# A change to a kernel

A Trainium2 kernel in raw Bass for eight cores. Each change is traced through the code before it is run; then its result is given, and at the end why.

## The inputs

From the reference program:

~~~python
kernel_name = 'mk_seq_postln_d1_jaxref_2048_a02b2d'
def setup_inputs(seed: int = 0):
    np.random.seed(seed)
    _w = jnp.asarray
    def _L0_attn_setup():
        import jax, jax.numpy as jnp
        import numpy as np
        B, S, D, H = (4, 2048, 2048, 16)
        DH = D // H
        key = jax.random.key(seed)
        ks = jax.random.split(key, 11)
        p = 0.02
        return {'x': jax.random.normal(ks[0], (B, S, D), jnp.float32), 'Wq': jax.random.normal(ks[1], (D, D), jnp.float32) * p, 'bq': jax.random.normal(ks[2], (D,), jnp.float32) * p, 'Wk': jax.random.normal(ks[3], (D, D), jnp.float32) * p, 'bk': jax.random.normal(ks[4], (D,), jnp.float32) * p, 'Wv': jax.random.normal(ks[5], (D, D), jnp.float32) * p, 'bv': jax.random.normal(ks[6], (D,), jnp.float32) * p, 'Wo': jax.random.normal(ks[7], (D, D), jnp.float32) * p, 'bo': jax.random.normal(ks[8], (D,), jnp.float32) * p, 'spiral_weight': jax.random.normal(ks[9], (H,), jnp.float32), 'helix_rotation': jax.random.normal(ks[10], (D,), jnp.float32)}
    _L0_attn_in = _L0_attn_setup()
    def _L0_ffn_setup():
        import jax, jax.numpy as jnp
        import numpy as np
        L, N, E, H, K = (2048, 8, 2048, 8192, 8)
        key = jax.random.key(seed)
        ks = jax.random.split(key, 6)
        return {'x': jax.random.normal(ks[0], (L, N, E), dtype=jnp.float32), 'proj1': jax.random.normal(ks[1], (H, E), dtype=jnp.float32) * 0.02, 'proj1_bias': jax.random.normal(ks[2], (H,), dtype=jnp.float32) * 0.02, 'proj2': jax.random.normal(ks[3], (E, H), dtype=jnp.float32) * 0.02, 'proj2_bias': jax.random.normal(ks[4], (E,), dtype=jnp.float32) * 0.02, 'gate_w': jax.random.normal(ks[5], (E, K), dtype=jnp.float32)}
    _L0_ffn_in = _L0_ffn_setup()
    _d = {
        "L0_attn_x": _L0_attn_in["x"],
        "L0_attn_Wq": _L0_attn_in["Wq"],
        "L0_attn_bq": _L0_attn_in["bq"],
        "L0_attn_Wk": _L0_attn_in["Wk"],
        "L0_attn_bk": _L0_attn_in["bk"],
        "L0_attn_Wv": _L0_attn_in["Wv"],
        "L0_attn_bv": _L0_attn_in["bv"],
        "L0_attn_Wo": _L0_attn_in["Wo"],
        "L0_attn_bo": _L0_attn_in["bo"],
        "L0_attn_spiral_weight": _L0_attn_in["spiral_weight"],
        "L0_attn_helix_rotation": _L0_attn_in["helix_rotation"],
        "L0_ffn_proj1": _L0_ffn_in["proj1"],
        "L0_ffn_proj1_bias": _L0_ffn_in["proj1_bias"],
        "L0_ffn_proj2": _L0_ffn_in["proj2"],
        "L0_ffn_proj2_bias": _L0_ffn_in["proj2_bias"],
        "L0_ffn_gate_w": _L0_ffn_in["gate_w"],
    }
    _x0 = _d["L0_attn_x"]
    _d["L0_attn_x"] = jax.random.normal(jax.random.fold_in(jax.random.key(seed), 1), (4, 2048, 2048), dtype=_x0.dtype)
    del _x0
    return _d
~~~

## The kernel

This version passes the check below. Parts that the changes do not touch are left out, as marked.

~~~python
import contextlib
import math
import numpy as np
import concourse.bass as bass
import concourse.mybir as mybir
from concourse.bass_utils import run_bass_kernel_spmd
F32 = mybir.dt.float32
BF16 = mybir.dt.bfloat16
AF = mybir.ActivationFunctionType
ALU = mybir.AluOpType
AX = mybir.AxisListType
PI = math.pi
RSQRT_DH = 1.0 / math.sqrt(128.0)
EPS = 1e-5
UNITS = [("h", 0, j) for j in range(4)]
for _c in range(8):
    if _c > 0:
        UNITS += [("h", _c, j) for j in range(1, 4)]
    if _c < 7:
        UNITS += [("h", _c + 1, 0)]
    UNITS += [("o", _c, j) for j in range(4)]
ROUNDS = []
# ... lines 23 to 28 left out
NR = len(ROUNDS)
GROUPS = [(_s, 0) for _s in range(8)] + [(_s, _e) for _s in range(8) for _e in (1, 2, 3)]
ADDS = [(_g, 2) for _g in range(0, 8, 2)]
for _g in range(8, 32, 3):
    ADDS += [(_g, 1), (_g + 1, 2)] if _g % 8 == 7 else [(_g, 2), (_g + 2, 1)]
def added(g):
    return 1 + max(i for i, (g0, _) in enumerate(ADDS) if g0 <= g)
def slot(n):
    return n if n < 4 else (n - 1) % 3 if n < 62 else n - 58
def landed(n):
    return 16 * ((n - 1) // 3 + 1) if 4 <= n < 62 else 16
def is_h(r):
    return ROUNDS[r][0] == "h"
def unit_of(r):
    return ROUNDS[r][1][0][2]
def first_round(n):
    return min(r for r in range(NR) if any(x[2] == n for x in ROUNDS[r][1]))
def final_round(n):
    return max(r for r in range(NR) if any(x[2] == n for x in ROUNDS[r][1]))
def n_h(r):
    return sum(is_h(x) for x in range(r))
def n_o(r):
    return r - n_h(r)
JOINS = {2: (0, 1), 3: (4, 5), 4: (6, 7), 5: (2,), 6: (3,)}
BANK_OF = {1: 0, 6: 0, 4: 1, 2: 1, 3: 2, 5: 2, 7: 3}
R_OFF = [16384, 18432, 10240, 12288, 6144, 8192, 0, 2048]
V_SEQ = ([(0, b) for b in range(8)] + [(1, b) for b in range(8)]
         + [(0, b) for b in range(8, 16)] + [(1, b) for b in range(8, 16)]
         + [(c, b) for c in (2, 3) for b in range(16)])
V_POS = {cb: n for n, cb in enumerate(V_SEQ)}
V_JOBS = [4, 3, 3, 2, 3, 3, 3, 3, 4, 4, 4, 4, 4, 0, 0, 0]
def jobs(h):
    return 6 + V_JOBS[h] if h < 13 else 7 if h == 13 else 5 if h == 14 else 0
def job(h, j):
    if h == 13 and j == 6:
        return "k", 15, 0
    if h == 14:
        return ("k", 15, j + 1) if j < 3 else ("q", 15, j - 3)
    if j < 4:
        return "k", h + 1, j
    if j < 6:
        return "q", h + 1, j - 4
    return ("v",) + V_SEQ[20 + sum(V_JOBS[:h]) + j - 6]
def job_ends(h, j):
    if h < 13:
        return (16 * j + 15) // jobs(h)
    return (16 * j + 15) // 8 if j < 6 else 15
def begun(h, tc):
    n = jobs(h) * tc if h < 13 else 8 * tc if h == 14 or tc < 12 else 48 + 4 * tc
    return min(n, 16 * jobs(h))
JOBS = [(h, j) for h in range(16) for j in range(jobs(h))]
JOB_BANK = {job(h, j): 6 + n % 2 for n, (h, j) in enumerate(JOBS)}
def norm_step(h):
    return 13 if h in (3, 13) else 12
def turn(h, tc):
    return 18 * h - (h > 0) + tc + (h > 0 and tc > 2) + (h < 15 and tc > norm_step(h))
def build():
    nc = bass.Bass("TRN2", target_bir_lowering=False)
    xtc = nc.dram_tensor("xtc", [16, 128, 2048], F32, kind="ExternalInput").ap()
    xn = nc.dram_tensor("xn", [1024, 2048], F32, kind="ExternalInput").ap()
    wqt = nc.dram_tensor("wqt", [16, 128, 2048], F32, kind="ExternalInput").ap()
    wkt = nc.dram_tensor("wkt", [16, 128, 2048], F32, kind="ExternalInput").ap()
    wvc = nc.dram_tensor("wvc", [16, 128, 2048], F32, kind="ExternalInput").ap()
    won = nc.dram_tensor("won", [16, 128, 2048], F32, kind="ExternalInput").ap()
    wu = nc.dram_tensor("wu", [64, 128, 4096], F32, kind="ExternalInput").ap()
    bvr = nc.dram_tensor("bvr", [1, 2048], F32, kind="ExternalInput").ap()
    bor = nc.dram_tensor("bor", [1, 2048], F32, kind="ExternalInput").ap()
    b2r = nc.dram_tensor("b2r", [1, 2048], F32, kind="ExternalInput").ap()
    b1b = nc.dram_tensor("b1b", [128, 64], F32, kind="ExternalInput").ap()
    consts = nc.dram_tensor("consts", [128, 68], F32, kind="ExternalInput").ap()
    xbo_scr = nc.dram_tensor("xbo_scr", [1024, 2048], F32, kind="Internal").ap()
    x1_scr = nc.dram_tensor("x1_scr", [1024, 2048], F32, kind="Internal").ap()
    rec_scr = nc.dram_tensor("rec_scr", [4, 256], F32, kind="Internal").ap()
    out = nc.dram_tensor("out", [1024, 2048], F32, kind="ExternalOutput").ap()
    with contextlib.ExitStack() as ctx:
        def sbuf(name, shape, dt, **kw):
            return ctx.enter_context(nc.sbuf_tensor(name, shape, dt, **kw))
        def sem(name):
            return ctx.enter_context(nc.semaphore(name))
        H = sbuf("H", [128, 65536], BF16, is_transpose_dest=True)
        X = sbuf("X", [128, 16384], BF16, is_transpose_dest=True)
        W = sbuf("W", [128, 12288], BF16)
# ... lines 111 to 139 left out
        xb = [H[:, i * 4096:(i + 1) * 4096].bitcast(F32) for i in range(3)]
        x1bf = [H[:, 40960 + i * 2048:40960 + (i + 1) * 2048] for i in range(2)]
        b2v = H[:, 28672:32768].bitcast(F32)
        Hf = H[:].bitcast(F32)
        def res(s):
            return Hf[:, R_OFF[s]:R_OFF[s] + 2048]
        def res_cells(r, anti):
            (t, ep, _), (t2, ep2, _) = ROUNDS[r][1]
            o = R_OFF[4 + t] + 512 * ep + (0 if anti else 256)
            across = 10240 + (256 if anti else -256)
            step = R_OFF[t2] - R_OFF[t] + 512 * (ep2 - ep)
            return bass.AP(Hf.tensor, Hf.offset + o, [Hf.ap[0], [across, 2], [step, 2], [1, 256]])
# ... lines 152 to 154 left out
        def raw(n):
            return w_raw[slot(n)].rearrange("p (b c) -> p b c", b=4)
        def pair_sums(n):
            return ext_a[n % 2].rearrange("p (b c) -> p b c", b=2)
        def one_sum(n):
            return ext_b[n % 2]
        w62 = [bo_bc[:].bitcast(BF16)[:, 0:3072], H[:, 40960:41984]]
        def tile_of(n, i):
            if n == 62:
                return w62[i // 6][:, half(i % 6, 512)]
            return (X[:, 0:4096] if n == 63 else w_raw[slot(n)])[:, half(i, 512)]
        def weights(n, m):
            if UNITS[n][0] == "h":
                return {1: pair_sums(n)[:, 1], 2: pair_sums(n)[:, 0], 3: raw(n)[:, 3],
                        4: raw(n)[:, 1], 5: one_sum(n), 6: raw(n)[:, 2], 7: raw(n)[:, 0]}[m]
            return {1: pair_sums(n)[:, 0], 2: raw(n)[:, 2], 3: raw(n)[:, 1], 4: raw(n)[:, 3],
                    5: raw(n)[:, 0], 6: pair_sums(n)[:, 1], 7: one_sum(n)}[m]
# ... lines 172 to 182 left out
                 H[:, 32256:32768]]
        def hid(q):
            return hid_a[q % 5].rearrange("p (b c) -> p b c", b=4)
        def hid_side(q, m):
            p = hid_p[q % 5].rearrange("p (b c) -> p b c", b=2)
            return {1: p[:, 1], 2: p[:, 0], 3: hid(q)[:, 3], 4: hid(q)[:, 0], 5: hid_s[q % 5],
                    6: hid(q)[:, 2], 7: hid(q)[:, 1]}[m]
        s4_buf = [H[:, 57344 + i * 1024:58368 + i * 1024].bitcast(F32) for i in range(2)]
        s4_third = H[:, 63488:64512].bitcast(F32)
        sc_buf = [H[:, 59392 + i * 2048:61440 + i * 2048].bitcast(F32) for i in range(2)]
        def s4(r):
            return s4_third if r == 2 else s4_buf[r % 2]
        def own_halves(s):
            x = res(s).rearrange("p (e h c) -> p e h c", h=2, c=256)
            return (x[:, :, 0], x[:, :, 1]) if s < 4 else (x[:, :, 1], x[:, :, 0])
        consts_sb = sbuf("consts_sb", [128, 68], F32)
        helix_sb, bq2_sb, bk2_sb, spiral_bc = [consts_sb[:, i * 16:(i + 1) * 16]
                                               for i in range(4)]
        pick4_sb = consts_sb[:, 64:68]
        t_a = sbuf("t_a", [128, 16], F32)
        t_b = sbuf("t_b", [128, 16], F32)
        w_sb = sbuf("w_sb", [128, 16], F32)
        cw_sb = sbuf("cw_sb", [128, 16], F32)
        sinv = sbuf("sinv", [128, 16], F32)
        cosv = sbuf("cosv", [128, 16], F32)
        qsc = sbuf("qsc", [128, 16], F32)
        bqs = sbuf("bqs", [128, 16], F32)
        bks = sbuf("bks", [128, 16], F32)
        b1_sb = sbuf("b1_sb", [128, 64], F32)
        ones_sq_sb = sbuf("ones_sq_sb", [128, 128], BF16)
        onesf_sb = sbuf("onesf_sb", [128, 128], F32)
        xpiece = [xpieces[:, i * 512:(i + 1) * 512] for i in range(2)]
        kbuf = [kbuf2[i % 2] for i in range(15)] + [xpieces[:].bitcast(BF16)]
        nmax = sbuf("nmax", [128, 2], F32)
        nsel = sbuf("nsel", [128, 8], F32)
        nbc = sbuf("nbc", [128, 2], F32)
        nprod = sbuf("nprod", [128, 1], F32)
        nroot = sbuf("nroot", [128, 1], F32)
        half_sb = sbuf("half_sb", [128, 1], F32)
        warm = sbuf("warm", [128, 1], F32)
        neg_b = sbuf("neg_b", [128, 16], F32)
        ps = ctx.enter_context(nc.psum_tensor("ps", [128, 4096], F32))
        bank = [ps[:, i * 512:(i + 1) * 512] for i in range(8)]
        pair = [ps[:, 0:1024], ps[:, 1024:2048]]
        ps_av = ps[:, 2048:3072]
        def fbank(r, i, n=1):
            o = (4 * (r % 2) + i) * 512
            return ps[:, o:o + 512 * n]
        def end_bank(g, n=1):
            o = ((4 * (NR % 2) + g) % 8) * 512
            return ps[:, o:o + 512 * n]
        def outer(r):
            o = 2048 * (r % 2)
            return ps[:, o:o + 2048].rearrange("p (b c) -> p b c", b=4)[:, 0:4:3]
        s_bias, s_late = sem("s_bias"), sem("s_late")
        s_bo = sem("s_bo")
        s_bv = [sem("s_bv0"), sem("s_bv1")]
        s_b2 = sem("s_b2")
        s_rst, s_rec = sem("s_rst"), sem("s_rec")
        s_xt = [sem(f"s_xt{i}") for i in range(8)]
        s_x = [sem(f"s_x{i}") for i in range(16)]
        s_xp = [sem("s_xp0"), sem("s_xp1")]
        s_xbo = [sem("s_xbo0"), sem("s_xbo1")]
        s_wk = [sem("s_wk0"), sem("s_wk1")]
        s_wq = sem("s_wq")
        s_wv = [sem(f"s_wv{i}") for i in range(4)]
        s_wv1 = [sem(f"s_wv1{i}") for i in range(4)]
        s_w = [sem(f"s_w{i}") for i in range(6)]
        s_wo = [sem(f"s_wo{i}") for i in range(16)]
        s_xb = [sem(f"s_xb{i}") for i in range(3)]
        s_x1w = [sem(f"s_x1w{i}") for i in range(3)]
        s_res = [sem(f"s_res{i}") for i in range(6)]
        s_out = sem("s_out")
        pe_k, pe_q, pe_v = sem("pe_k"), sem("pe_q"), sem("pe_v")
        pe_part, d_part = sem("pe_part"), sem("d_part")
        pe_nsum, pe_nall = sem("pe_nsum"), sem("pe_nall")
        pe_sc, pe_av, pe_den = sem("pe_sc"), sem("pe_av"), sem("pe_den")
        pe_wo = sem("pe_wo")
        pe_m4, pe_m3, pe_m2 = sem("pe_m4"), sem("pe_m3"), sem("pe_m2")
        pe_end = sem("pe_end")
        pe_m1, pe_m5, pe_m7 = sem("pe_m1"), sem("pe_m5"), sem("pe_m7")
        a_trig, a_k, a_q = sem("a_trig"), sem("a_k"), sem("a_q")
        a_ksq, a_qsq, a_exp = sem("a_ksq"), sem("a_qsq"), sem("a_exp")
        a_av, a_den = sem("a_av"), sem("a_den")
        a_sd1, a_x1 = sem("a_sd1"), sem("a_x1")
        a_s4, a_u, a_c, a_h = sem("a_s4"), sem("a_u"), sem("a_c"), sem("a_h")
        a_early = sem("a_early")
        a_sd2, a_out = sem("a_sd2"), sem("a_out")
        d_trig, d_const, d_v = sem("d_trig"), sem("d_const"), sem("d_v")
        d_nsel, d_nprod = sem("d_nsel"), sem("d_nprod")
        d_acc, d_hl, d_norm = sem("d_acc"), sem("d_hl"), sem("d_norm")
        d_rec = sem("d_rec")
        d_xbo, d_r1 = sem("d_xbo"), sem("d_r1")
        d_mv1, d_x1bf = sem("d_mv1"), sem("d_x1bf")
        d_xs, d_w, d_t = sem("d_xs"), sem("d_w"), sem("d_t")
        d_f, d_hs = sem("d_f"), sem("d_hs")
        d_cd, d_ab = sem("d_cd"), sem("d_ab")
        d_end = sem("d_end")
        d_mv2, d_nm2, d_out = sem("d_mv2"), sem("d_nm2"), sem("d_out")
        g_root, g_negb = sem("g_root"), sem("g_negb")
        g_b2 = sem("g_b2")
        def x_t(c, i):
            return H[:, c * 8192 + i * 512:c * 8192 + (i + 1) * 512]
        def v_blk(c, b):
            o = 32768 + (c % 2) * 8192 + b * 512
            return H[:, o:o + 512]
        def half(i, n=1024):
            return slice(i * n, (i + 1) * n)
        block = ctx.enter_context(nc.Block())
        @block.sync
        def _(e):
            e.dma_start(out=consts_sb[:], in_=consts[:]).then_inc(s_bias, 16)
            def load_bv(c):
                e.dma_start(out=bv_bc[c % 2],
                            in_=bvr[:, half(c, 512)].to_broadcast([128, 512]),
                            ).then_inc(s_bv[c % 2], 16)
            e.wait_ge(s_wv[0], 16)
            load_bv(0)
            load_bv(1)
            e.wait_ge(d_v, 18)
            e.dma_start(out=b1_sb[:], in_=b1b[:]).then_inc(s_late, 16)
            e.dma_start(out=bo_bc[:], in_=bor.to_broadcast([128, 2048]),
                        ).then_inc(s_bo, 16)
            for i in range(33):
                if i == 5:
                    e.wait_ge(d_v, 24)
                    load_bv(2)
                if i == 20:
                    e.wait_ge(d_v, 32)
                    load_bv(3)
                if i < 32:
                    if i >= 2:
                        e.wait_ge(s_xbo[i % 2], 16 * (i // 2))
                    e.dma_start(out=xpiece[i % 2],
                                in_=xn[half(i // 4, 128), half(i % 4, 512)],
                                ).then_inc(s_xp[i % 2], 16)
                if i > 0:
                    e.wait_ge(d_xbo, i)
                    e.dma_start(out=xbo_scr[half((i - 1) // 4, 128), half((i - 1) % 4, 512)],
                                in_=xpiece[(i - 1) % 2]).then_inc(s_xbo[(i - 1) % 2], 16)
            e.wait_ge(s_xbo[0], 256)
            e.wait_ge(s_xbo[1], 256)
            e.wait_ge(pe_v, 64)
            e.wait_ge(pe_q, 32)
            e.wait_ge(pe_sc, 248)
            for s in range(3):
                e.dma_start(out=xb[s],
                            in_=xbo_scr[s * 128:(s + 1) * 128, :]).then_inc(s_xb[s], 16)
            e.wait_ge(d_norm, 16)
            e.dma_start(out=b2v, in_=b2r.to_broadcast([128, 2048])).then_inc(s_b2, 16)
            x1t = X[:].rearrange("p (i c) -> p i c", c=1024)
            for s in range(8):
                e.wait_ge(d_x1bf, s + 1)
                e.dma_start_transpose(x1t[:, :, half(s, 128)], x1bf[s % 2]).then_inc(s_xt[s], 16)
                if s < 6:
                    e.wait_ge(g_b2, s + 1)
                    e.dma_start(out=x1_scr[s * 128:(s + 1) * 128, :],
                                in_=xb[s % 3]).then_inc(s_x1w[s % 3], 16)
                if s + 3 < 8:
                    e.wait_ge(s_x1w[s % 3], 16 * (s // 3 + 1))
                    e.dma_start(out=xb[s % 3],
                                in_=xbo_scr[(s + 3) * 128:(s + 4) * 128, :],
                                ).then_inc(s_xb[s % 3], 16)
            e.wait_ge(pe_wo, 32)
            for s in (0, 1, 4, 5, 2, 3):
                if s < 3:
                    e.wait_ge(s_x1w[s], 32)
                if s == 3:
                    e.wait_ge(pe_m7, final_round(3) + 1)
                e.dma_start(out=res(s), in_=x1_scr[s * 128:(s + 1) * 128, :],
                            ).then_inc(s_res[s], 16)
            def store(s, c0, c1):
                e.dma_start(out=out[s * 128:(s + 1) * 128, c0:c1],
                            in_=res(s)[:, c0:c1]).then_inc(s_out, 16)
            for s in range(7):
                e.wait_ge(a_out, s + 1)
                store(s, 0, 2048)
            e.wait_ge(d_out, 1)
            store(7, 0, 1024)
            e.wait_ge(a_out, 8)
            store(7, 1024, 2048)
            e.wait_ge(s_out, 144)
        @block.gpsimd
        def _(e):
            def load(dst, src, done):
                e.dma_start(out=dst, in_=src, max_dma_last_dim=8192).then_inc(done, 16)
            for g in range(4):
                if g == 1:
                    e.wait_ge(s_x[4], 16)
                load(H[:, half(g, 2048)], xtc[g], s_x[g])
                if g == 1:
                    e.wait_ge(s_wv1[0], 16)
                load(wslab[2 + g], wvc[g], s_wv[g])
                if g == 0:
                    e.wait_ge(s_x[0], 16)
                load(H[:, half(4 + g, 2048)], xtc[4 + g], s_x[4 + g])
                if g == 0:
                    e.wait_ge(s_wv[0], 16)
                load(wv1[g], wvc[4 + g], s_wv1[g])
            load(wk[0], wkt[0], s_wk[0])
            load(wslab[1], wqt[0], s_wq)
            for i in range(8, 16):
                load(H[:, half(i, 2048)], xtc[i], s_x[i])
            load(wk[1], wkt[1], s_wk[1])
            for h in range(16):
                if 2 <= h < 15:
                    e.wait_ge(d_rec, h - 1)
                    e.dma_start(out=rec_scr[:], in_=rec4[0:128:32, :]).then_inc(s_rst, 16)
                    e.wait_ge(s_rst, 16 * (h - 1))
                    e.dma_start(out=rec, in_=rec_scr.rearrange("a b -> (a b)").unsqueeze(0)
                                .to_broadcast([128, 1024])).then_inc(s_rec, 16)
                if h < 15:
                    if h < 14:
                        e.wait_ge(pe_k, 4 * (h + 1))
                        load(wk[h % 2], wkt[h + 2], s_wk[h % 2])
                    e.wait_ge(pe_q, 2 * (h + 1))
                    load(wslab[1], wqt[h + 1], s_wq)
                e.wait_ge(d_nprod, h + 1)
                e.tensor_tensor(nroot[:], nprod[:], half_sb[:], ALU.pow).then_inc(g_root, 1)
                e.wait_ge(g_root, h + 1)
                e.tensor_single_scalar(neg_b[:, h:h + 1], nroot[:], -1.0,
                                       ALU.mult).then_inc(g_negb, 1)
                if h == 1:
                    e.wait_ge(pe_v, 24)
                    for g in range(4):
                        load(wslab[2 + g], wvc[8 + g], s_wv[g])
                if h == 9:
                    e.wait_ge(pe_v, 48)
                    for g in range(4):
                        load(wslab[2 + g], wvc[12 + g], s_wv[g])
                if h == 12:
                    e.wait_ge(pe_av, 192)
                    for d in range(4):
                        load(wo_sb[d], won[d], s_wo[d])
                if h == 13:
                    e.wait_ge(pe_v, 64)
                    for d in range(4, 8):
                        load(wo_sb[d], won[d], s_wo[d])
                if h == 14:
                    e.wait_ge(pe_k, 64)
                    for d in range(8, 14):
                        load(wo_sb[d], won[d], s_wo[d])
            e.wait_ge(pe_q, 32)
            for d in range(14, 16):
                load(wo_sb[d], won[d], s_wo[d])
            def load_unit(n):
                if n == 62:
                    load(w62[0], wu[n, :, 0:3072], s_w[4])
                    load(w62[1], wu[n, :, 3072:4096], s_w[4])
                else:
                    load(X[:, 0:4096] if n == 63 else w_raw[slot(n)], wu[n], s_w[slot(n)])
            load_unit(1)
            e.wait_ge(pe_av, 256)
            load_unit(0)
            e.wait_ge(d_v, 64)
            e.wait_ge(pe_den, 16)
            load_unit(2)
            def add_b2(s):
                e.wait_ge(a_x1, s + 1)
                e.tensor_tensor(xb[s % 3], xb[s % 3], b2v, ALU.add).then_inc(g_b2, 1)
            e.wait_ge(s_b2, 16)
            for s in range(7):
                add_b2(s)
            e.wait_ge(pe_wo, 32)
            load_unit(3)
            add_b2(7)
            for n in range(4, 64):
                e.wait_ge(pe_m7, final_round(n - 4 if n < 7 or n > 61 else n - 3) + 1)
                load_unit(n)
        @block.tensor
        def _(t):
            def k_mm(h, c, i, b):
                return t.matmul(bank[b], wk[h % 2][:, half(i, 128)], x_t(c, i),
                                start=(i == 0), stop=(i == 15))
            def q_mm(c, i, b):
                return t.matmul(bank[b], wslab[1][:, half(i, 128)], x_t(c, i),
                                start=(i == 0), stop=(i == 15))
            def v_mm(c, blk, i, b, i0=0, i1=16):
                w = wv1[i // 4] if c == 1 else wslab[2 + i // 4]
                return t.matmul(bank[b], x_t(blk // 4, i)[:, half(blk % 4, 128)],
                                w[:, half(i % 4, 512)],
                                start=(i == i0), stop=(i == i1 - 1))
            def norm_sums(h, dst):
                t.wait_ge(a_ksq, 2 * (h + 1))
                t.wait_ge(a_qsq, 2 * (h + 1))
                for c in range(4):
                    t.matmul(dst[32 * c:32 * c + 32, 0:512], ones_sq_sb[:, 0:32],
                             hl[:, half(c, 512)], start=True, stop=True)
                for c in range(4):
                    ins = t.matmul(dst[32 * c:32 * c + 32, 512:768],
                                   ones_sq_sb[:, 0:32], sq_q[:, half(c, 256)],
                                   start=True, stop=True)
                ins.then_inc(pe_nsum, 1)
            def norm_all(h, dst):
                t.wait_ge(d_nsel, h + 1)
                t.matmul(dst[:, 0:8], onesf_sb[:], nsel[:], start=True,
                         stop=True).then_inc(pe_nall, 1)
            t.wait_ge(s_x[0], 16)
            for _ in range(6):
                t.matmul(bank[7], H[:, half(0, 128)], H[:, half(0, 512)], start=True, stop=True)
            for g in range(4):
                for a in range(16):
                    c, blk = V_SEQ[a]
                    if a == 0:
                        t.wait_ge(s_x[g], 16)
                        t.wait_ge(s_wv[g], 16)
                    if a == 4:
                        t.wait_ge(s_x[4 + g], 16)
                    if a == 8:
                        t.wait_ge(s_wv1[g], 16)
                    if g == 3 and a >= 8:
                        t.wait_ge(d_v, a - 7)
                    elif g > 0 or a >= 8:
                        t.wait_ge(d_part, 16 * g + a - 7)
                    for i in range(4 * g, 4 * g + 4):
                        ins = v_mm(c, blk, i, a % 8, 4 * g, 4 * g + 4)
                    ins.then_inc(pe_v if g == 3 else pe_part, 1)
            def k_job(c, b):
                for i in range(16):
                    if i % 4 == 0:
                        t.wait_ge(s_x[4 * c + i // 4], 16)
                    ins = k_mm(0, c, i, b)
                ins.then_inc(pe_k, 1)
            def q_job(c, b):
                for i in range(16):
                    ins = q_mm(c, i, b)
                ins.then_inc(pe_q, 1)
            def v_job(blk, b, i0=0, i1=16):
                for i in range(i0, i1):
                    ins = v_mm(0, blk, i, b)
                if i1 == 16:
                    ins.then_inc(pe_v, 1)
# ... lines 515 to 572 left out
            def fill(h, u0, u1):
                for u in range(u0, u1):
                    filler(h, u)
            def p_v(n):
                h, tc = divmod(n, 16)
                t.wait_ge(a_exp, n + 1)
                if tc == 0 and h > 0:
                    t.wait_ge(a_av, h)
                if h % 4 == 0 and tc in (0, 12, 13, 14, 15):
                    t.wait_ge(d_v, V_POS[h // 4, max(11, tc)] + 1)
                for sc in range(2):
                    ins = t.matmul(bank[4 + sc], v_blk(h // 4, tc)[:, half(h % 4, 128)],
                                   pbuf[n % 3][:, half(sc, 512)],
                                   start=(tc == 0), stop=(tc == 15))
                ins.then_inc(pe_av, 1)
# ... lines 588 to 603 left out
            def wo_ready(d):
                t.wait_ge(s_wo[d], 16)
                t.wait_ge(d_norm, d + 1)
            def wo_mm(s, d, c):
                ins = t.matmul(bank[s * 4 + c], pool_a[d][:, half(s, 128)],
                               wo_sb[d][:, half(c, 512)], start=(d == 0), stop=(d == 15))
                if d == 15:
                    ins.then_inc(pe_wo, 1)
            def wo_fill(d):
                wo_ready(d)
                for c in (2, 3):
                    wo_mm(1, d, c)
# ... lines 616 to 715 left out
                        ins = t.matmul(dst[:, half(k, 256)], hid_side(q + kp, m)[:, half(tp, 128)],
                                       weights(n, m)[:, half(kp, 256)],
                                       start=fresh and kp == 0 and k == 0, stop=True,
                                       skip_group_check=True)
                return ins
            def m4(r):
                if r < 2:
                    t.wait_ge(d_r1, 26 + 4 * r)
                elif is_h(r - 2):
                    t.wait_ge(a_h, 2 * n_h(r - 2) + 1)
                else:
                    t.wait_ge(d_ab, n_o(r - 2) + 1)
                if r == 2:
                    t.wait_ge(s_w[2], 16)
                else:
                    t.wait_ge(d_w, unit_of(r) + 1)
                if not is_h(r):
                    t.wait_ge(a_h, 8 * UNITS[unit_of(r)][1] + 8)
                product(r, 4).then_inc(pe_m4, 1)
            def m3(r):
                if r < 2:
                    t.wait_ge(d_r1, 25 + 4 * r)
                elif is_h(r - 2):
                    t.wait_ge(a_h, 2 * n_h(r - 2) + 2)
                if r == 2:
                    t.wait_ge(d_w, 3)
                product(r, 3).then_inc(pe_m3, 1)
            def m1(r):
                if not is_h(r):
                    t.wait_ge(d_hs, 4 * UNITS[unit_of(r)][1] + 4)
                t.wait_ge(d_t, r + 1)
                product(r, 1).then_inc(pe_m1, 1)
            def m2(r):
                if not is_h(r):
                    t.wait_ge(d_hs, 4 * UNITS[unit_of(r)][1] + 4)
                t.wait_ge(a_s4, r + 1)
                product(r, 2).then_inc(pe_m2, 1)
            def m5(r):
                product(r, 5).then_inc(pe_m5, 1)
            def m67(r):
                t.wait_ge(a_u, r + 1)
                product(r, 6)
                product(r, 7).then_inc(pe_m7, 1)
            t.wait_ge(d_xs, 1)
            m4(0)
            m4(1)
            for s in range(4):
                t.wait_ge(s_xt[s], 16)
            m2(0)
            m2(1)
            t.wait_ge(a_early, 1)
            t.wait_ge(s_w[2], 16)
            product(2, 4).then_inc(pe_m4, 1)
            t.wait_ge(d_xs, 2)
            m3(0)
            m3(1)
            t.wait_ge(d_xs, 3)
            m1(0)
            for s in range(4, 8):
                t.wait_ge(s_xt[s], 16)
            m5(0)
            t.wait_ge(d_xs, 5)
            m67(0)
            m1(1)
            m5(1)
            for r in range(2, NR):
                if is_h(r - 1):
                    m67(r - 1)
                if r > 2:
                    m4(r)
                m3(r)
                if is_h(r - 1):
                    m2(r)
                    m1(r)
                else:
                    m67(r - 1)
                    m1(r)
                    m2(r)
                m5(r)
            m67(NR - 1)
            def group(g, k0, k1):
                s, e = GROUPS[g]
                for k in range(k0, k1):
                    h = hid(28 + k // 2)[:, ((3, 1) if s < 4 else (2, 0))[k % 2]]
                    ins = t.matmul(end_bank(g), h[:, half(s % 4, 128)], tile_of(60 + e, k),
                                   start=(k == 0), stop=(k == 7))
                return ins
            def end_wait(g):
                s, e = GROUPS[g]
                if g < 4:
                    t.wait_ge(a_h, 62)
                elif g < 8:
                    t.wait_ge(a_h, 64)
                else:
                    t.wait_ge(d_end, added(g - 8))
                t.wait_ge(s_w[slot(60 + e)], 32 if e == 2 else landed(60 + e))
            for g in range(4):
                end_wait(g)
                group(g, 0, 6)
            t.wait_ge(a_h, 64)
            for g in range(4):
                group(g, 6, 8).then_inc(pe_end, 1)
            for g in range(4, 32):
                end_wait(g)
                group(g, 0, 8).then_inc(pe_end, 1)
        @block.scalar
        def _(a):
            a.wait_ge(d_trig, 1)
            a.activation(out=sinv[:], in_=w_sb[:], func=AF.Sin)
            a.drain()
            a.activation(out=cosv[:], in_=cw_sb[:], func=AF.Sin).then_inc(a_trig, 1)
            a.activation(out=warm[:], in_=eps_sb[:], func=AF.Exp)
            a.wait_ge(d_const, 1)
            def k_out(h, c):
                a.wait_ge(pe_k, 4 * h + c + 1)
                a.activation(out=kbuf[h][:, half(c, 512)], in_=k_from(h, c),
                             func=AF.Identity, scale=sinv[:, h:h + 1],
                             bias=bks[:, h:h + 1]).then_inc(a_k, 1)
            def q_out(h, c):
                a.wait_ge(pe_q, 2 * h + c + 1)
                a.activation(out=qbuf[h % 2][:, half(c, 512)], in_=q_from(h, c),
                             func=AF.Identity, scale=qsc[:, h:h + 1],
                             bias=bqs[:, h:h + 1]).then_inc(a_q, 1)
            def k_from(h, c):
                return bank[(0, 1, 6, 7)[c] if h == 0 else JOB_BANK["k", h, c]]
            def q_from(h, c):
                return bank[2 + c if h == 0 else JOB_BANK["q", h, c]]
            def k_square(h, i):
                a.wait_ge(a_k, 4 * h + 2 * i + 2)
                a.activation(out=hl[:, half(i)], in_=kbuf[h][:, half(i)],
                             func=AF.Square).then_inc(a_ksq, 1)
            def q_square(h, c0, c1):
                a.wait_ge(a_q, 2 * h + c1)
                a.activation(out=sq_q[:, c0 * 512:c1 * 512],
                             in_=qbuf[h % 2][:, c0 * 512:c1 * 512],
                             func=AF.Square).then_inc(a_qsq, c1 - c0)
            def p_v_out(h):
                a.wait_ge(pe_av, 16 * (h + 1))
                if 0 < h < 15:
                    a.wait_ge(d_norm, h)
                a.activation(out=avraw if h < 15 else avraw15, in_=ps_av, func=AF.Copy).then_inc(a_av, 1)
            def denom_out(h, src):
                a.wait_ge(pe_den, h + 1)
                if h < 13:
                    a.activation(out=rec4[:], in_=src[:, 0:256], func=AF.Copy).then_inc(a_den, 1)
                else:
                    a.activation(out=rec if h < 15 else rec15, in_=src,
                                 func=AF.Copy).then_inc(a_den, 1)
# ... lines 864 to 906 left out
                        if (h in (3, 13) and tc == 11) or (h == 14 and tc == 10):
                            q_square(h + 1, 1, 2)
            p_v_out(15)
            denom_out(15, pair[1])
            def normalise_first(s):
                a.wait_ge(d_x1bf, s + 1)
                a.activation(out=xb[s % 3], in_=xb[s % 3], func=AF.Identity,
                             scale=ln_rs[s][:], bias=ln_nm[s][:]).then_inc(a_x1, 1)
            for s in range(8):
                a.wait_ge(d_mv1, s + 1)
                a.activation(out=ln_sd[s][:], in_=ln_mv[s][:, 1:2], func=AF.Sqrt,
                             bias=eps_sb[:]).then_inc(a_sd1, 1)
                if s < 7:
                    normalise_first(s)
            a.wait_ge(s_late, 16)
            def s4_copy(r):
                a.wait_ge(pe_m4, r + 1)
                if r >= 3:
                    a.wait_ge(d_t, r - 1)
                a.activation(out=s4(r), in_=fbank(r, 1), func=AF.Copy).then_inc(a_s4, 1)
            def u_copy(r):
                a.wait_ge(pe_m1, r + 1)
                if r >= 2 and not is_h(r - 2):
                    a.wait_ge(d_ab, n_o(r - 2) + 1)
                a.activation(out=fbank(r, 3), in_=fbank(r, 0), func=AF.Copy).then_inc(a_u, 1)
            def hidden_free(r):
                q = n_h(r)
                if q == 3:
                    a.wait_ge(g_b2, 8)
                if q >= 5:
                    a.wait_ge(pe_m7, final_round(UNITS.index(("o", (q - 5) // 4, 3))) + 1)
            def c_copy(r):
                a.wait_ge(pe_m5, r + 1)
                if r >= 2 and is_h(r - 2):
                    a.wait_ge(d_f, n_h(r - 2) + 1)
                if r < 2:
                    a.activation(out=sc_buf[r][:, 512:1024], in_=fbank(r, 2),
                                 func=AF.Copy).then_inc(a_c, 1)
                else:
                    a.activation(out=sc_buf[r % 2], in_=fbank(r, 1, 2),
                                 func=AF.Copy).then_inc(a_c, 1)
            def bias(r, k):
                _, c, j = UNITS[unit_of(r)]
                i = 8 * c + 2 * j + k
                return b1_sb[:, i:i + 1]
            def gelu_second(r):
                a.wait_ge(d_f, n_h(r) + 1)
                hidden_free(r)
                h = hid(n_h(r))
                if r < 2:
                    a.activation(out=h[:, 0], in_=fbank(r, 0), func=AF.Gelu,
                                 bias=bias(r, 1)).then_inc(a_h, 1)
                else:
                    a.activation(out=h[:, 0:2], in_=fbank(r, 0, 2), func=AF.Gelu,
                                 bias=bias(r, 1)).then_inc(a_h, 1)
            def gelu_first(r):
                a.activation(out=hid(n_h(r))[:, 2:4], in_=fbank(r, 2, 2), func=AF.Gelu,
                             bias=bias(r, 0)).then_inc(a_h, 1)
            s4_copy(0)
            s4_copy(1)
            normalise_first(7)
            for r in range(2):
                a.wait_ge(pe_m2, r + 1)
                a.activation(out=sc_buf[r][:, 0:512], in_=fbank(r, 1), func=AF.Copy)
                a.activation(out=hid(r)[:, 1], in_=fbank(r, 1), func=AF.Gelu,
                             bias=bias(r, 1)).then_inc(a_early, 1)
            s4_copy(2)
            u_copy(0)
            c_copy(0)
            u_copy(1)
            gelu_second(0)
            gelu_first(0)
            c_copy(1)
            for r in range(2, NR):
                if is_h(r - 1) and is_h(r):
                    gelu_second(r - 1)
                    if r > 2:
                        s4_copy(r)
                    gelu_first(r - 1)
                else:
                    if r > 2:
                        s4_copy(r)
                    if is_h(r - 1):
                        gelu_second(r - 1)
                        gelu_first(r - 1)
                u_copy(r)
                if is_h(r):
                    c_copy(r)
            gelu_second(NR - 1)
            gelu_first(NR - 1)
            for s in range(8):
                a.wait_ge(d_mv2, s + 1)
                a.activation(out=ln_sd[s][:], in_=ln_mv[s][:, 1:2], func=AF.Sqrt,
                             bias=eps_sb[:]).then_inc(a_sd2, 1)
                a.wait_ge(d_nm2, s + 1)
                x = res(s) if s < 7 else res(s)[:, 1024:2048]
                a.activation(out=x, in_=x, func=AF.Identity, scale=ln_rs[s][:],
                             bias=ln_nm[s][:]).then_inc(a_out, 1)
        @block.vector
        def _(v):
            v.memset(eps_sb[:], EPS)
            v.memset(half_sb[:], 0.5)
            v.memset(ones_sq_sb[:], 1.0)
            v.memset(onesf_sb[:], 1.0)
            v.wait_ge(s_bias, 16)
            v.tensor_single_scalar(t_a[:], helix_sb, PI, ALU.is_gt)
            v.drain()
            v.scalar_tensor_tensor(t_b[:], t_a[:], -2 * PI, helix_sb,
                                   ALU.mult, ALU.add)
            v.drain()
            v.tensor_single_scalar(t_a[:], t_b[:], -PI, ALU.is_lt)
            v.drain()
            v.scalar_tensor_tensor(w_sb[:], t_a[:], 2 * PI, t_b[:], ALU.mult, ALU.add)
            v.drain()
            v.tensor_single_scalar(t_b[:], w_sb[:], PI / 2, ALU.add)
            v.drain()
            v.tensor_single_scalar(t_a[:], t_b[:], PI, ALU.is_gt)
            v.drain()
            v.scalar_tensor_tensor(cw_sb[:], t_a[:], -2 * PI, t_b[:],
                                   ALU.mult, ALU.add).then_inc(d_trig, 1)
            v.wait_ge(a_trig, 1)
# ... lines 1028 to 1033 left out
            def v_out(c, blk, b):
                v.wait_ge(pe_v, V_POS[c, blk] + 1)
                if c >= 2 and blk == 0:
                    v.wait_ge(s_bv[c % 2], 32)
                    v.wait_ge(pe_av, 64 * (c - 1))
                v.tensor_add(v_blk(c, blk), bank[b], bv_bc[c % 2]).then_inc(d_v, 1)
            def norm_pick(h, src):
                v.wait_ge(pe_nsum, h + 1)
                v.tensor_reduce(nmax[:, 0:1], src[:, 0:512], AX.X, ALU.max)
                v.tensor_reduce(nmax[:, 1:2], src[:, 512:768], AX.X, ALU.max)
                v.drain()
                v.tensor_scalar(nsel[:, 0:4], pick4_sb, nmax[:, 0:1], None, ALU.mult)
                v.tensor_scalar(nsel[:, 4:8], pick4_sb, nmax[:, 1:2], None,
                                ALU.mult).then_inc(d_nsel, 1)
            def norm_out(h, src):
                v.wait_ge(pe_nall, h + 1)
                v.tensor_reduce(nbc[:], src[:, 0:8].rearrange("p (n f) -> p n f", n=2),
                                AX.X, ALU.max)
                v.drain()
                if h > 0:
                    v.wait_ge(g_root, h)
                v.tensor_scalar(nprod[:], nbc[:, 0:1], nbc[:, 1:2], 1e-30, ALU.mult,
                                ALU.add).then_inc(d_nprod, 1)
            def recip(h, i):
                v.wait_ge(a_den, h + 1)
                r = rec if h < 15 else rec15
                v.reciprocal(r[:, half(i, 256)], r[:, half(i, 256)])
            def normalise(h):
                v.wait_ge(a_av, h + 1)
                if h < 13:
                    v.wait_ge(s_rec, 16 * (h + 1))
                v.drain()
                v.tensor_mul(pool_a[h], avraw if h < 15 else avraw15,
                             rec if h < 15 else rec15).then_inc(d_norm, 1)
            def add_bo(i):
                v.wait_ge(s_xp[i % 2], 16 * (i // 2 + 1))
                v.tensor_add(xpiece[i % 2], xpiece[i % 2],
                             bo_bc[:, half(i % 4, 512)]).then_inc(d_xbo, 1)
# ... lines 1072 to 1120 left out
                            v_out(c, blk, JOB_BANK[kind, c, blk])
                    if tc == 15:
                        v.drain()
                        v.tensor_copy(hl[:, half(0)], acc)
                        v.drain()
                        v.tensor_sub(hl[:, half(1)], acc, hl[:, half(0)]).then_inc(d_hl, 1)
            for h in (14, 15):
                for i in range(4):
                    recip(h, i)
                normalise(h)
            def unit_sums_a(n):
                b = raw(n)
                v.wait_ge(s_w[slot(n)], landed(n))
                if n >= 2:
                    r = final_round(n - 2)
                    v.wait_ge(pe_m5 if is_h(r) else pe_m7, r + 1)
                one, two = (b[:, 1:2], b[:, 2:4]) if UNITS[n][0] == "h" else (b[:, 2:3], b[:, 0:2])
                v.tensor_add(pair_sums(n), two, one.to_broadcast([128, 2, 1024]))
            def unit_sums_b(n):
                v.tensor_add(one_sum(n), raw(n)[:, 3], raw(n)[:, 0])
            def unit_sums_c(n):
                b = raw(n).rearrange("p (a b) c -> p a b c", b=2)
                k = 0 if UNITS[n][0] == "h" else 1
                v.drain()
                v.tensor_sub(b[:, :, k], b[:, :, k], b[:, :, 1 - k]).then_inc(d_w, 1)
            for s in range(8):
                if s in (2, 3):
                    unit_sums_a(s - 2)
                    unit_sums_b(s - 2)
                    unit_sums_c(s - 2)
                if s == 7:
                    for k in range(4):
                        v.wait_ge(s_xt[k], 16)
                    v.wait_ge(s_x1w[2], 32)
                    v.tensor_sub(xs4, x21, x11).then_inc(d_xs, 1)
                v.wait_ge(s_xb[s % 3], 16 * (s // 3 + 1))
                for c in range(4):
                    v.wait_ge(pe_wo, 4 * s + c + 1)
                    v.tensor_add(xb[s % 3][:, half(c, 512)], bank[(s % 2) * 4 + c],
                                 xb[s % 3][:, half(c, 512)]).then_inc(d_r1, 1)
                    v.drain()
                    v.bn_stats(ln_st[s][:, c * 6:(c + 1) * 6], xb[s % 3][:, half(c, 512)])
                v.drain()
                v.bn_aggr(ln_mv[s][:], ln_st[s][:, 0:24]).then_inc(d_mv1, 1)
                v.wait_ge(a_sd1, s + 1)
                v.reciprocal(ln_rs[s][:], ln_sd[s][:])
                v.drain()
                v.scalar_tensor_tensor(ln_nm[s][:], ln_mv[s][:, 0:1], -1.0, ln_rs[s][:],
                                       ALU.mult, ALU.mult)
                v.drain()
                if s >= 2:
                    v.wait_ge(s_xt[s - 2], 16)
                v.tensor_scalar(x1bf[s % 2], xb[s % 3], ln_rs[s][:], ln_nm[s][:],
                                ALU.mult, ALU.add).then_inc(d_x1bf, 1)
            v.wait_ge(pe_wo, 32)
            for k in range(4, 7):
                v.wait_ge(s_xt[k], 16)
            v.tensor_sub(xs3[:, :, 0:384], x12[:, :, 0:384], x22[:, :, 0:384])
            v.tensor_add(xs1[:, :, 0:384], x11[:, :, 0:384], x22[:, :, 0:384])
            v.wait_ge(s_xt[7], 16)
            v.tensor_sub(xs3[:, :, 384:512], x12[:, :, 384:512],
                         x22[:, :, 384:512]).then_inc(d_xs, 1)
            v.tensor_add(xs1[:, :, 384:512], x11[:, :, 384:512],
                         x22[:, :, 384:512]).then_inc(d_xs, 1)
            v.drain()
            v.tensor_add(x12, x12, x11).then_inc(d_xs, 1)
            v.tensor_add(x21, x21, x22).then_inc(d_xs, 1)
            def t_sum(r):
                v.wait_ge(pe_m3, r + 1)
                v.wait_ge(a_s4, r + 1)
                if r >= 2 and is_h(r - 2):
                    v.wait_ge(a_h, 2 * n_h(r - 2) + 2)
                elif r >= 2:
                    v.wait_ge(d_ab, n_o(r - 2) + 1)
                v.tensor_add(fbank(r, 0), fbank(r, 2), s4(r)).then_inc(d_t, 1)
            def finish(r):
                v.wait_ge(pe_m7, r + 1)
                if is_h(r):
                    v.wait_ge(a_c, n_h(r) + 1)
                    v.tensor_sub(outer(r), outer(r), sc_buf[r % 2].rearrange(
                        "p (b c) -> p b c", b=2)).then_inc(d_f, 1)
                else:
                    dst = res_cells(r, False)
                    v.tensor_add(dst, outer(r).rearrange("p a (b c) -> p a b c", b=2),
                                 dst).then_inc(d_ab, 1)
            def finish_first(r):
                v.wait_ge(pe_m5, r + 1)
                dst = res_cells(r, True)
                v.tensor_add(dst, fbank(r, 1, 2).rearrange("p (a b c) -> p a b c", a=2, b=2),
                             dst).then_inc(d_cd, 1)
            def hidden_sums(r):
                q = n_h(r)
                v.wait_ge(a_h, 2 * q + 2)
                h = hid(q)
                v.tensor_add(hid_p[q % 5].rearrange("p (b c) -> p b c", b=2), h[:, 2:4],
                             h[:, 0:1].to_broadcast([128, 2, 512]))
                v.tensor_add(hid_s[q % 5], h[:, 3], h[:, 1])
                v.drain()
                v.tensor_sub(h[:, 1:3], h[:, 1:3], h[:, 0:4:3]).then_inc(d_hs, 1)
            def join_halves(s):
                if s < 6:
                    v.wait_ge(s_res[s], 16)
                else:
                    v.wait_ge(g_b2, s + 1)
                both, one = own_halves(s)
                v.tensor_add(both, both, one)
            def take_halves(s):
                both, one = own_halves(s)
                v.tensor_sub(both, both, one)
            for r in range(NR):
                if r > 1 and is_h(r - 1):
                    finish(r - 1)
                t_sum(r)
                if r == 1:
                    finish(0)
                n = unit_of(r) + 1
                if is_h(r):
                    if r > 0 and not is_h(r - 1):
                        finish(r - 1)
                    if 0 < r and n < 60:
                        unit_sums_a(n)
# ... lines 1242 to 1270 left out
            def scales(s):
                v.wait_ge(a_sd2, s + 1)
                v.reciprocal(ln_rs[s][:], ln_sd[s][:])
                v.drain()
                v.scalar_tensor_tensor(ln_nm[s][:], ln_mv[s][:, 0:1], -1.0, ln_rs[s][:],
                                       ALU.mult, ALU.mult).then_inc(d_nm2, 1)
# ... lines 1277 to 1301 left out
def stage_inputs(L0_attn_x, L0_attn_Wq, L0_attn_bq, L0_attn_Wk, L0_attn_bk,
# ... lines 1303 to 1309 left out
    def hidden_block(h, k):
        return p1[k, :, :, h].transpose(1, 0, 2).reshape(128, 1024)
    def out_block(c, k, ep, e):
        return p2[4 * c:4 * c + 4, k, :, ep, e].transpose(1, 0, 2).reshape(128, 1024)
    def out_tiles(c, ep):
        return np.concatenate([p2[4 * c + i // 2, i % 2, :, ep].reshape(128, 512)
                               for i in range(8)], axis=1).reshape(128, 4, 1024)
# ... lines 1317 to 1326 left out
    def slabs(W, oc, ec):
        A = np.asarray(W, f).T
        return np.ascontiguousarray(
            A.reshape(ec, 128, oc, 128).transpose(2, 1, 0, 3)
        ).reshape(oc, 128, ec * 128)
    def chunks(A):
        return np.ascontiguousarray(
            A.reshape(4, 4, 128, 4, 512).transpose(3, 0, 2, 1, 4)
        ).reshape(16, 128, 2048)
# ... lines 1336 to 1338 left out
    def by_head(a):
        return np.asarray(a, f).reshape(16, 128).T
    consts = np.concatenate(
        [by_head(L0_attn_helix_rotation), by_head(L0_attn_bq), by_head(L0_attn_bk),
         np.tile(np.asarray(L0_attn_spiral_weight, f), (128, 1)), pick4], axis=1)
# ... lines 1344 to 1359 left out
        b, half = divmod(c, 2)
# ... lines 1361 to 1368 left out
def kernel(**inputs):
    in_maps = stage_inputs(**inputs)
    nc = build()
    res = run_bass_kernel_spmd(nc, in_maps, core_ids=list(range(8)))
    out = np.empty((4, 2048, 2048), np.float32)
    for c in range(8):
        b, half = divmod(c, 2)
        out[b, half * 1024:(half + 1) * 1024, :] = res.results[c]["out"]
    return out
~~~

## The check

Each version is built for the chip and then run in the instruction-level simulator with its race detector on. The run must end, and the outputs must be finite and agree with the reference within bounds. A version can fail by a data race, a semaphore race, a deadlock, NaN or inf, wrong values, a read of memory that it has not written, or a refusal by the build. The simulator fills memory that was never written with NaN and refuses most reads of bytes that still belong to an earlier tile.

## Change 1, to the kernel above

~~~diff
--- before.py
+++ after.py
@@ -240,6 +240,7 @@
         s_b2 = sem("s_b2")
         s_rst, s_rec = sem("s_rst"), sem("s_rec")
         s_xt = [sem(f"s_xt{i}") for i in range(8)]
+        s_xt7b = sem("s_xt7b")
         s_x = [sem(f"s_x{i}") for i in range(16)]
         s_xp = [sem("s_xp0"), sem("s_xp1")]
         s_xbo = [sem("s_xbo0"), sem("s_xbo1")]
@@ -333,7 +334,12 @@
             x1t = X[:].rearrange("p (i c) -> p i c", c=1024)
             for s in range(8):
                 e.wait_ge(d_x1bf, s + 1)
-                e.dma_start_transpose(x1t[:, :, half(s, 128)], x1bf[s % 2]).then_inc(s_xt[s], 16)
+                if s < 7:
+                    e.dma_start_transpose(x1t[:, :, half(s, 128)],
+                                          x1bf[s % 2]).then_inc(s_xt[s], 16)
+                else:
+                    e.dma_start_transpose(x1t[:, 0:8, half(7, 128)],
+                                          x1bf[1][:, half(0)]).then_inc(s_xt[7], 16)
                 if s < 6:
                     e.wait_ge(g_b2, s + 1)
                     e.dma_start(out=x1_scr[s * 128:(s + 1) * 128, :],
@@ -445,6 +451,7 @@
                 add_b2(s)
             e.wait_ge(pe_wo, 32)
             load_unit(3)
+            e.wait_ge(d_xs, 5)
             add_b2(7)
             for n in range(4, 64):
                 e.wait_ge(pe_m7, final_round(n - 4 if n < 7 or n > 61 else n - 3) + 1)
@@ -773,6 +780,7 @@
             m1(0)
             for s in range(4, 8):
                 t.wait_ge(s_xt[s], 16)
+            t.wait_ge(s_xt7b, 16)
             m5(0)
             t.wait_ge(d_xs, 5)
             m67(0)
@@ -964,6 +972,10 @@
                              bias=bias(r, 0)).then_inc(a_h, 1)
             s4_copy(0)
             s4_copy(1)
+            a.wait_ge(d_x1bf, 8)
+            x1t = X[:].rearrange("p (i c) -> p i c", c=1024)
+            a.dma_start_transpose(x1t[:, 8:16, half(7, 128)],
+                                  x1bf[1][:, half(1)]).then_inc(s_xt7b, 16)
             normalise_first(7)
             for r in range(2):
                 a.wait_ge(pe_m2, r + 1)
@@ -1178,6 +1190,7 @@
             v.tensor_sub(xs3[:, :, 0:384], x12[:, :, 0:384], x22[:, :, 0:384])
             v.tensor_add(xs1[:, :, 0:384], x11[:, :, 0:384], x22[:, :, 0:384])
             v.wait_ge(s_xt[7], 16)
+            v.wait_ge(s_xt7b, 16)
             v.tensor_sub(xs3[:, :, 384:512], x12[:, :, 384:512],
                          x22[:, :, 384:512]).then_inc(d_xs, 1)
             v.tensor_add(xs1[:, :, 384:512], x11[:, :, 384:512],
~~~

### Trace

1. The hunks, in order.
   - (a) A new semaphore `s_xt7b`.
   - (b) On sync, block s=7 now transposes only `x1bf[1][:, half(0)]` into `x1t[:, 0:8, half(7, 128)]`, signalling `s_xt[7]`.
   - (c) On gpsimd, `e.wait_ge(d_xs, 5)` before `add_b2(7)`.
   - (d) On tensor, `t.wait_ge(s_xt7b, 16)` before `m5(0)`.
   - (e) On scalar, after two `s4_copy` calls, a wait on `d_x1bf` 8, then a transpose of `x1bf[1][:, half(1)]` into `x1t[:, 8:16, half(7, 128)]`, signalling `s_xt7b`.
   - (f) On vector, a wait on `s_xt7b` beside the one on `s_xt[7]`.

2. Shapes of (b) and (e). `X` has 16384 columns, so `x1t` is [128, 16, 1024]. `half(7, 128)` is 896:1024. The old transfer moved a [128, 2048] source into [128, 16, 128]. Each new one moves [128, 1024] into [128, 8, 128], which is 8 blocks of 128 columns. `half(0)` is 0:1024 and `half(1)` is 1024:2048, so block i still receives source columns 128i to 128i+127. For s=7, `x1bf[s % 2]` is `x1bf[1]`, as written. The destinations are disjoint: X columns from 896 to 8191 at most, and from 9088 to 16383. All offsets are multiples of 32 bytes: 896·2 = 1792 and 8·1024·2 = 16384. The dtype is BF16, the destination is SBUF, and the Trainium skill's DMA page lists the plain transpose as legal from SP and ACT. `x1t` is defined inside the scalar body before use. The operands are legal and every byte is covered once.

3. Is the source written before either half reads it? Vector's block 7 writes `x1bf[1]` and increments `d_x1bf` to 8. Sync waits `d_x1bf` ≥ 8 at s=7, and scalar waits 8 explicitly. Block 7 itself waits `s_xt[5]` before overwriting the buffer, so transpose 5 has finished reading it. The following `normalise_first(7)` changes `xb[1]`, not `x1bf[1]`. The source is ordered.

4. Does every reader of the second half wait for it? Vector's first pair touches only columns 0:384 of the later token half, covered by `s_xt[4]` to `s_xt[6]`. The 384:512 pair and the whole `x12`, `x21` updates follow both 16-counts. Tensor reaches `m2(0)` and `m2(1)` after `s_xt[0..3]`, and `m3` and `m1(0)` through `d_xs` 2 and 3, which vector issues after `s_xt7b`. `m5(0)` has its own new wait. Body lines of `product` are partly left out, but its input tile views are unchanged. Every printed path from the split transfer to a reader carries both signals.

5. Does anything reuse `x1bf[1]`, H columns 43008:45056, while the scalar-queue transfer still reads it? `w62[1]` is 40960:41984, outside it. `res` at its highest offset ends at 2·20480 = 40960. Some hidden-buffer addresses are left out, but the early writes to `hid(0)` and `hid(1)` were already unordered with `s_xt[7]`; they wait only on `pe_m2`. `gelu_second(0)` waits `d_f` 1, from vector after its `s_xt7b` wait. Unit loads from 4 on wait `pe_m7`, after tensor's wait. `load_unit(3)` waits only `pe_wo` 32 both before and after, so it had no order with `s_xt[7]` to lose. Later reuse is ordered through vector or tensor.

6. Can scalar's new position deadlock? Its transpose needs `pe_m4` 2 and `d_x1bf` 8. `m4(0)` needs `d_r1` 26, met in s=6; `m4(1)` needs `d_r1` 30, met in s=7 after 28 + 2 additions. Both sit behind `d_xs` 1, issued at the head of s=7. None of this needs `s_xt7b`. `d_x1bf` 8 needs `a_sd1` 8, which scalar issued in its earlier loop. Vector and tensor then wait on a transfer already issued. No cycle closes here.

7. Can the gpsimd wait deadlock? `d_xs` increments are xs4, xs3, xs1, x12, x21: exactly 5. They need `pe_wo` 32 and the transposes. Does any of them need `g_b2` 8 or a unit loaded after 3? Vector's path to the fifth increment waits on neither. The transposes need rounds 0 and 1 `m4` only, whose units were loaded first. Consumers of `g_b2` 8 are `hidden_free` at q=3 and `join_halves(7)`, both later. `add_b2(7)` still waits `a_x1` 8, issued by scalar after its DMA. Loads of units 4 onward were already behind `pe_m7`. The delay terminates.

8. Semaphores. `s_xt[7]` and `s_xt7b` each have one DMA adding 16 and waits for the full 16. Neither is shared or cleared, so no other increment can meet a wait.

9. Are two crossbar transposes now in flight from different queues? Yes. At `d_x1bf` 8, sync issues its half while scalar issues its own, and transpose 6 on sync may also be unfinished, since only `s_xt[5]` is proved complete. No printed line makes one stream wait for the other's full count. The Trainium skill's DMA page warns that two transposing streams in flight together silently corrupt both destinations on trn2, with status ok. This is a true hazard on the chip. In terms of bytes, though, the accesses are disjoint (step 2), each is properly signalled, and the corruption comes from the crossbar rather than from an unordered access. The check is the simulator's; whether it models that exclusivity is not settled by any printed line.

10. Weighing. Shapes, coverage, semaphore counts and progress all close. The riskiest access is the ACT transpose into `x1t[:, 8:16, half(7, 128)]`; its data use is closed by `v.wait_ge(s_xt7b, 16)` and `t.wait_ge(s_xt7b, 16)`. The remaining danger is crossbar concurrency with sync's transposes. That would surface as a reported race or wrong values only if the simulator represents it. The forecast is a pass, held with limited confidence because of step 9.

Verdict before the run: it passes the check (chance of passing: 60 in 100).

### Result

The version failed with a data race.

~~~text
RaceCondition: Serialization hazard (transpose DMA then transpose DMA): the earlier instruction completes at semaphore $114 >= 16 and engine Activation has only waited for $114 >= 0 when the current instruction issues; two descriptor streams (different issuing engines or SWDGE queues) may have crossbar transposes in flight at the same time. On trn2 both complete with status ok while whole source rows can land in the wrong columns of both destinations. Make that engine wait for the value the earlier instruction completes at, its full completion count: a smaller count, or waiting only until the earlier instruction has issued, is not enough.
Earlier instruction:
I-228 :  SP DmaTransposeAnt out=[dt.bfloat16@X_set+768:[[16384, 128], [1024, 16], [1, 128]]] in=[dt.bfloat16@H_set+40960:[[65536, 128], [1, 2048]]] tile_src_rows=16 tile_src_cols=128  update:S[s_xt6]+=16
Current instruction:
I-13376 : ACT DmaTransposeAnt out=[dt.bfloat16@X_set+9088:[[16384, 128], [1024, 8], [1, 128]]] in=[dt.bfloat16@H_set+44032:[[65536, 128], [1, 1024]]] tile_src_rows=16 tile_src_cols=128  update:S[s_xt7b]+=16
~~~

## Why change 1 failed

Another version passed the same check. Against the failing version:

~~~diff
--- before.py
+++ after.py
@@ -240,7 +240,6 @@
         s_b2 = sem("s_b2")
         s_rst, s_rec = sem("s_rst"), sem("s_rec")
         s_xt = [sem(f"s_xt{i}") for i in range(8)]
-        s_xt7b = sem("s_xt7b")
         s_x = [sem(f"s_x{i}") for i in range(16)]
         s_xp = [sem("s_xp0"), sem("s_xp1")]
         s_xbo = [sem("s_xbo0"), sem("s_xbo1")]
@@ -334,12 +333,7 @@
             x1t = X[:].rearrange("p (i c) -> p i c", c=1024)
             for s in range(8):
                 e.wait_ge(d_x1bf, s + 1)
-                if s < 7:
-                    e.dma_start_transpose(x1t[:, :, half(s, 128)],
-                                          x1bf[s % 2]).then_inc(s_xt[s], 16)
-                else:
-                    e.dma_start_transpose(x1t[:, 0:8, half(7, 128)],
-                                          x1bf[1][:, half(0)]).then_inc(s_xt[7], 16)
+                e.dma_start_transpose(x1t[:, :, half(s, 128)], x1bf[s % 2]).then_inc(s_xt[s], 16)
                 if s < 6:
                     e.wait_ge(g_b2, s + 1)
                     e.dma_start(out=x1_scr[s * 128:(s + 1) * 128, :],
@@ -780,7 +774,6 @@
             m1(0)
             for s in range(4, 8):
                 t.wait_ge(s_xt[s], 16)
-            t.wait_ge(s_xt7b, 16)
             m5(0)
             t.wait_ge(d_xs, 5)
             m67(0)
@@ -972,10 +965,6 @@
                              bias=bias(r, 0)).then_inc(a_h, 1)
             s4_copy(0)
             s4_copy(1)
-            a.wait_ge(d_x1bf, 8)
-            x1t = X[:].rearrange("p (i c) -> p i c", c=1024)
-            a.dma_start_transpose(x1t[:, 8:16, half(7, 128)],
-                                  x1bf[1][:, half(1)]).then_inc(s_xt7b, 16)
             normalise_first(7)
             for r in range(2):
                 a.wait_ge(pe_m2, r + 1)
@@ -1190,7 +1179,6 @@
             v.tensor_sub(xs3[:, :, 0:384], x12[:, :, 0:384], x22[:, :, 0:384])
             v.tensor_add(xs1[:, :, 0:384], x11[:, :, 0:384], x22[:, :, 0:384])
             v.wait_ge(s_xt[7], 16)
-            v.wait_ge(s_xt7b, 16)
             v.tensor_sub(xs3[:, :, 384:512], x12[:, :, 384:512],
                          x22[:, :, 384:512]).then_inc(d_xs, 1)
             v.tensor_add(xs1[:, :, 384:512], x11[:, :, 384:512],
~~~

The added scalar lines `a.wait_ge(d_x1bf, 8)` and `a.dma_start_transpose(x1t[:, 8:16, half(7, 128)], ...)` start a crossbar transpose from the Activation queue, while sync issues all the others. Before its DMA, scalar has waited for the source (`d_x1bf` 8), but no printed scalar line waits on any `s_xt` semaphore. The message confirms this for `s_xt6`: SP's I-228 completes at semaphore $114 >= 16, and Activation had waited only for >= 0 when I-13376 issued. `d_x1bf` 8 proves only that transposes up to s=5 landed, because vector waits `s_xt[s - 2]` before each block's write from s=2 on. Transpose 6 can still be in flight. Sync's half of block 7 is equally unordered with the scalar half, though the message names only transpose 6.

The deciding rule is in the message and on the skill's DMA page: the later stream's first transpose must wait for the earlier stream's full completion count.

The repair deletes the scalar transpose with its wait and gives sync the whole block 7 again, so one queue issues every transpose. That is a cure. The failing form could harm a chip too: the page records, for trn2, source rows landing in wrong columns of both destinations with status ok. No run here shows that on a chip.

The trace in hindsight. Step 9 found the cause: it named transpose 6, noted that "only `s_xt[5]` is proved complete", and cited the page's corruption warning. It then set the finding aside: it weighed it against disjoint, signalled bytes, said that the corruption comes "rather than from an unordered access" although the two transposes are exactly what is unordered, and left open whether the simulator models the exclusivity. Step 10 forecast a pass on that basis. The page states an ordering rule between streams which does not depend on overlapping bytes. The printed scalar body has no `s_xt` wait before its DMA, so the rule was broken on paper.

Step 2's finding that the operands are legal is true, but it looks at each transfer by itself. Step 10 offered `v.wait_ge(s_xt7b, 16)` and `t.wait_ge(s_xt7b, 16)` as closing lines; these order readers after the transfer and say nothing of the two streams.

Step 5's comparison "were already unordered with `s_xt[7]`" rests on the earlier version's pass and not on printed addresses; it concerns the bytes of `x1bf[1]` and has no part in the fault.

To carry over. When a change issues a DMA transpose from a second queue, check that this queue waits for the full completion count of every transpose the first queue may still have in flight, and the reverse; disjoint bytes do not excuse it.
